# A change to a kernel

A Trainium2 kernel in raw Bass. Each change is traced through the code before it is run; then its result is given, and at the end why.

## The inputs

From the reference program:

~~~python
kernel_name = 'mk_conv_preact_d4_conv_nchw64_r2_ab813c'
~~~

The reference program's inputs, by name, type and shape:

~~~text
x: float32 [16, 32, 32, 32]
L0_conv_codebooks: float32 [8, 512, 32]
L1_conv_w_hidden: float32 [192, 32]
L1_conv_b_hidden: float32 [192]
L1_conv_w_dw: float32 [192, 3, 3]
L1_conv_b_dw: float32 [192]
L1_conv_w_proj: float32 [32, 64]
L1_conv_b_proj: float32 [32]
L1_conv_ln_w: float32 [64]
L1_conv_ln_b: float32 [64]
L2_conv_w_ud: float32 [32, 32, 9]
L2_conv_b_ud: float32 [32]
L2_conv_w_du: float32 [32, 32, 9]
L2_conv_b_du: float32 [32]
L2_conv_w_lr: float32 [32, 32, 9]
L2_conv_b_lr: float32 [32]
L2_conv_w_rl: float32 [32, 32, 9]
L2_conv_b_rl: float32 [32]
L3_conv_w_off: float32 [18, 32, 3, 3]
L3_conv_b_off: float32 [18]
L3_conv_g_gn_off: float32 [18]
L3_conv_b_gn_off: float32 [18]
L3_conv_w_dsc: float32 [32, 32, 9, 1]
L3_conv_b_dsc: float32 [32]
L3_conv_g_gn: float32 [32]
L3_conv_b_gn: float32 [32]
~~~

## The kernel

This version passes the check below. Parts that the changes do not touch are left out, as marked.

~~~python
from contextlib import ExitStack
import concourse.bass as bass
from concourse import mybir
F32 = mybir.dt.float32
BF16 = mybir.dt.bfloat16
F16 = mybir.dt.float16
U32 = mybir.dt.uint32
ALU = mybir.AluOpType
ACT = mybir.ActivationFunctionType
AX_X = mybir.AxisListType.X
P = 128
B, C, H, W = 16, 32, 32, 32
G = P // C
J = B // G
HW = H * W
BANK = 512
EPS = 1e-5
START = 1
NC, K = 8, 512
HALF = HW // 2
# ... lines 21 to 44 left out
def block_l0(nc, ps, X, io, const):
    ident16, iota, eps = const["ident16"], const["iota"], const["eps"]
    minus_iota, one, block_ones = const["minus_iota"], const["one"], const["block_ones"]
    with ExitStack() as ctx:
        def t(name, shape, dt=F32):
            return ctx.enter_context(nc.sbuf_tensor("l0_" + name, shape, dt))
        semaphores = []
        def sem(name):
            semaphores.append(ctx.enter_context(nc.semaphore("l0_" + name)))
            return semaphores[-1]
        res = t("res", [P, UNITS, HALF])
        stats = t("stats", [P, J, 2, 6])
        mv = t("mv", [P, J, 2])
        std = t("std", [P, J])
        rstd = t("rstd", [P, J])
# ... lines 60 to 88 left out
        s_in = sem("in")
# ... lines 90 to 115 left out
        s_off = sem("off_middle")
        s_product = sem("product")
        s_side = sem("side")
        s_sign = sem("sign")
        s_signed = sem("signed")
        s_out = sem("out")
        s_alone = sem("alone")
# ... lines 123 to 485 left out
PATCH = 8
PAIRS = H // PATCH
TOKT = HW // P
HID = 6 * C
QC = 2 * C
PADW = W + 2
TAPROWS = 3 * C + 4
PIX = PATCH * PATCH
PRODS = 4 + 4 * (PIX - 4) // 2
def block_l1(nc, ps, X, io, const):
    ident, eps = const["ident"], const["eps"]
    with ExitStack() as ctx:
        def t(name, shape, dt=F32):
            return ctx.enter_context(nc.sbuf_tensor("l1_" + name, shape, dt))
        semaphores = []
        def sem(name):
            semaphores.append(ctx.enter_context(nc.semaphore("l1_" + name)))
            return semaphores[-1]
        stats = t("stats", [P, J, 2, 6])
        mv = t("mv", [P, J, 2])
        std = t("std", [P, J])
        rstd = t("rstd", [P, J])
# ... lines 508 to 524 left out
        mean = t("mean", [P, TOKT])
# ... lines 526 to 533 left out
        s_in = sem("in")
# ... lines 535 to 538 left out
        s_xn = sem("xn")
# ... lines 540 to 556 left out
        s_out = sem("out")
        s_alone = sem("alone")
# ... lines 559 to 647 left out
            def quarter(j, prev, last):
                for g in range(G):
                    ahead = (g + 1, j) if g + 1 < G else None if last else (0, j + 1)
                    behind = (g - 1, j) if g else None if prev is None else (G - 1, prev)
                    dft(g, j, prev is None)
                    if ahead is not None:
                        conv(*ahead, (0, 1))
                    inverse(g, j)
                    if behind is not None:
                        turn(*behind)
                    if ahead is not None:
                        conv(*ahead, (2, 3))
                    if behind is not None:
                        project(*behind)
# ... lines 662 to 695 left out
            def quarter(j, prev, last):
                for g in range(G):
                    ahead = (g + 1, j) if g + 1 < G else None if last else (0, j + 1)
                    behind = (g - 1, j) if g else None if prev is None else (G - 1, prev)
                    for h in range(2):
                        act.wait_ge(s_dft, START + j * (4 * G) + (4 * g + h + 1))
                        act.wait_ge(s_prod, START + j * (2 * G) + (max(0, 2 * g - 1 + h) if g else 0))
                        nc.scalar.copy(qf[:, h, :], ps[0:PRODS, 2 + 2 * h, :]).then_inc(s_qf, 1)
                    if ahead is not None:
                        copy_qkv(*ahead, (0, 1))
                    if behind is not None:
                        copy_yt(*behind)
                    if ahead is not None:
                        copy_qkv(*ahead, (2,))
                    act.wait_ge(s_ln, START + j * (G * LN_STEPS) + (g * LN_STEPS + 4))
                    nc.scalar.activation(pstd[:], vsum[:], ACT.Sqrt, bias=eps[:],
                                         scale=1.0 / QC).then_inc(s_pstd, 1)
                    if ahead is not None:
                        copy_qkv(*ahead, (3,))
                    if g == 0 and prev is not None:
                        add_bias(prev)
                    if not last:
                        if g == 0:
                            for i in range(G):
                                act.wait_ge(s_xi[i], START + j * (16 * 3) + 16 * 3)
                        for n in range(3 * g, min(3 * g + 3, ACT_TAPS)):
                            lay_tap(nc.scalar.copy, n, j + 1).then_inc(s_xta, 1)
# ... lines 723 to 747 left out
        def _(dve):
            for i, js in enumerate((range(1), range(1, J))):
                for j in js:
                    for h in range(2):
                        at = j * HW + h * HALF
# ... lines 753 to 773 left out
            def add_output(j):
                xj = X[:, bass.ds(j * HW, HW)].rearrange("p (a r b c) -> p b a r c", r=PATCH, b=PAIRS, c=PATCH)
                for u in range(2):
                    dve.wait_ge(s_biased, START + j * 2 + (u + 1))
                    src = biased[:, u, :].rearrange("p (a x r c) -> p x a r c", x=2, r=PATCH, c=PATCH)
                    for x in range(2):
                        nc.vector.tensor_tensor(xj[:, 2 * u + x], xj[:, 2 * u + x], src[:, x],
                                                ALU.add).then_inc(s_out, 1)
            def quarter(j, prev, last):
# ... lines 783 to 822 left out
BLK = W // G
ROW = BLK + 2
SHIFTS = (-1, 0, 1)
STEPS = H - 1
DIRS = 4
def block_l2(nc, ps, X, io, const):
    ident, eps = const["ident"], const["eps"]
    with ExitStack() as ctx:
        def t(name, shape, dt=F32):
            return ctx.enter_context(nc.sbuf_tensor("l2_" + name, shape, dt))
        semaphores = []
        def sem(name):
            semaphores.append(ctx.enter_context(nc.semaphore("l2_" + name)))
            return semaphores[-1]
        stats = t("stats", [P, J, 2, 6])
        mv = t("mv", [P, J, 2])
        std = t("std", [P, J])
        rstd = t("rstd", [P, J])
        xn = t("xn", [P, J, HW])
        rows = t("rows", [P, H, B, ROW])
        columns = t("columns", [P, W, B, ROW])
        wt = t("wt", [P, DIRS, len(SHIFTS), P])
        bias = t("bias", [P, DIRS])
        s_in = sem("in")
# ... lines 847 to 849 left out
        s_xn = sem("xn")
# ... lines 851 to 854 left out
        s_out = sem("out")
# ... lines 856 to 867 left out
        def bank(turn, n, half):
# ... lines 869 to 873 left out
            first = 4 * BLK // 2 * half + n
            return z.rearrange("p (x b y) -> p x b y", x=BLK // 2, b=B), \
                columns[:, first:first + 4 * (BLK // 2 - 1) + 1:4, :, 1:1 + BLK]
        def leave(copy, e, turn, half, wait):
            wait(s_turned, START + 2 * turn + half + 1)
            for n in ((0, 1) if e == "dve" else (2, 3)):
                src, dst = bank(turn, n, half)
# ... lines 881 to 884 left out
        def _(sp):
            sp.dma_start(wt[:], io["l2_w"]).then_inc(s_in, 16)
            sp.dma_start(bias[:], io["l2_b"]).then_inc(s_in, 16)
            sp.wait_ge(s_in, START + 32)
        @block.gpsimd
        def _(pool):
            nc.gpsimd.memset(rows[:], 0.0).then_inc(s_border, 1)
            nc.gpsimd.memset(columns[:], 0.0).then_inc(s_border, 1)
        @block.tensor
        def _(pe):
# ... lines 895 to 898 left out
            for half in range(2):
                pe.wait_ge(s_xn, START + 2 * half + 2)
                for q in range(G):
                    for g in range(G):
                        image = xn[part(g), 2 * half:2 * half + 2].rearrange("p j (y x q) -> p q j y x", q=G, x=BLK)
                        mm = move(2 * g + half, g, q, image[:, q])
                mm.then_inc(s_turned, 1)
            for e in s_left:
                pe.wait_ge(s_left[e], START + 4)
            pe.wait_ge(s_in, START + 32)
            def step(d, i, parity, n):
# ... lines 910 to 914 left out
                for k, shift in enumerate(SHIFTS):
                    mm = pe.matmul(z, wt[:, d, k, :], line(d, previous(d, i), shift), start=False,
                                   stop=(k == len(SHIFTS) - 1))
                mm.then_inc(s_z, 1)
# ... lines 919 to 921 left out
            for half in range(2):
                for r in range(G):
                    for q in range(G):
                        at = 1 + BLK // 2 * half
                        mm = move(2 * q + half, q, r, rows[part(q), r::4, :, at:at + BLK // 2].rearrange("p y b x -> p x b y"))
                mm.then_inc(s_turned, 1)
# ... lines 928 to 932 left out
            for half in range(2):
                for g in range(G):
                    for r in range(G):
                        b = J * g + 2 * half
                        mm = move(2 * r + half, r, g, columns[part(r), :, b:b + 2, 1:1 + BLK].rearrange("p x j y -> p j y x"))
                mm.then_inc(s_turned, 1)
        @block.scalar
        def _(act):
            act.wait_ge(s_gn, START + 3 * J)
            nc.scalar.activation(std[:], mv[:, :, 1], ACT.Sqrt, bias=eps[:]).then_inc(s_std, 1)
            act.wait_ge(s_border, START + 2)
            for turn in range(2):
                for half in range(2):
                    leave(nc.scalar.copy, "act", turn, half, act.wait_ge)
        @block.vector
        def _(dve):
            dve.sem_inc(s_line, 1)
            for j in range(J):
                for h in range(2):
                    at = j * HW + h * HALF
                    nc.vector.bn_stats(stats[:, j, h, :], X[:, at:at + HALF]).then_inc(s_gn, 1)
            dve.wait_ge(s_gn, START + 2 * J)
            for j in range(J):
                nc.vector.bn_aggr(mv[:, j, :], stats[:, j]).then_inc(s_gn, 1)
            dve.wait_ge(s_std, START + 1)
            nc.vector.reciprocal(rstd[:], std[:]).then_inc(s_gn, 1)
            dve.wait_ge(s_gn, START + 3 * J + 1)
            for j in range(J):
                nc.vector.tensor_scalar(xn[:, j, :], X[:, j * HW:(j + 1) * HW], mv[:, j, 0:1], rstd[:, j:j + 1],
                                        ALU.subtract, ALU.mult).then_inc(s_xn, 1)
# ... lines 963 to 965 left out
            def step(d, i, parity, n):
# ... lines 967 to 969 left out
                nc.vector.scalar_tensor_tensor(out=row, in0=z, scalar=bias[:, d:d + 1], in1=row,
                                               op0=ALU.add, op1=ALU.max).then_inc(s_line, 1)
# ... lines 972 to 978 left out
                dve.wait_ge(s_left[e], START + 8)
            for d in range(2, DIRS):
                scan(dve, d, step)
            for half in range(2):
                dve.wait_ge(s_turned, START + 4 + half + 1)
                for r in range(G):
                    xj = X[:, HW * 2 * half:HW * (2 * half + 2)].rearrange("p (j y r x) -> p r j y x", j=2, r=G, x=W)
                    src = ps[:, 2 * r + half, :].rearrange("p (j y x) -> p j y x", j=2, x=W)
                    nc.vector.tensor_tensor(xj[:, r], xj[:, r], src, ALU.add).then_inc(s_out, 1)
            dve.wait_ge(s_out, START + 2 * G)
SNAKE = 9
MID = SNAKE // 2
EPITCH = W + 2 * MID
# ... lines 992 to 1023 stand in the diff
        semaphores = []
        def sem(name):
            semaphores.append(ctx.enter_context(nc.semaphore("l3_" + name)))
            return semaphores[-1]
        xstats = t("xstats", [P, J, 2, 6])
        xmv = t("xmv", [P, J, 2])
        std = t("std", [P, J])
# ... lines 1031 to 1059 stand in the diff
        s_gavg = [sem("gavg_off"), sem("gavg_out")]
        s_gstd = [sem("gstd_off"), sem("gstd_out")]
        s_off = sem("off")
        s_cum = sem("cum")
# ... lines 1064 to 1086 stand in the diff
                    sp.dma_start(out[J * g + j].rearrange("c h w -> c (h w)"),
                                 X[C * g:C * g + C, HW * j:HW * (j + 1)]).then_inc(s_store, 16)
# ... lines 1089 to 1238 stand in the diff
        def _(pool):
# ... lines 1240 to 1264 stand in the diff
                for j in js:
                    for h in range(2):
                        at = j * HW + h * HALF
                        nc.vector.bn_stats(xstats[:, j, h, :], X[:, at:at + HALF]).then_inc(s_gn[i], 1)
                dve.wait_ge(s_gn[i], START + 2 * len(js))
                for j in js:
                    nc.vector.bn_aggr(xmv[:, j, :], xstats[:, j]).then_inc(s_gn[i], 1)
                dve.wait_ge(s_std, START + i + 1)
                nc.vector.reciprocal(rstd[:, js.start:js.stop], std[:, js.start:js.stop]).then_inc(s_gn[i], 1)
# ... lines 1274 to 1360 stand in the diff
def dft_matrices(np):
    y, x = np.divmod(np.arange(PIX), PATCH)
    fa, fb, fc, seen = [], [], [], set()
    for v in range(PATCH):
        for u in range(PATCH):
            if (v, u) in seen:
                continue
            mirror = (-v % PATCH, -u % PATCH)
            seen |= {(v, u), mirror}
            angle = 2 * np.pi * ((v * y + u * x) % PATCH) / PATCH
            re, im = np.cos(angle), -np.sin(angle)
            if mirror == (v, u):
                fa, fb, fc = fa + [re], fb + [re], fc + [re / PIX]
# ... lines 1374 to 1379 left out
def lay_out(inputs, np):
# ... lines 1381 to 1383 left out
    a["codes"] = np.ascontiguousarray(books.reshape(NC, 2 * CHUNKS, P, C).transpose(2, 0, 1, 3))
# ... lines 1385 to 1408 left out
    taps = np.array([[inside[ky:ky + H, kx:kx + W] for ky in range(3)] for kx in range(3)] + [np.ones((3, H, W))])
# ... lines 1410 to 1428 left out
    a["l2_b"] = np.stack([np.tile(np.asarray(inputs["L2_conv_b_" + n]), G) for n in names], axis=1)
    def blocks(w, taps):
        m = np.zeros((G, C, taps, G, C), f)
        for g in range(G):
            m[g, :, :, g, 0:w.shape[0]] = w.transpose(1, 2, 0)
        return m.reshape(P, taps, P)
    def column(v):
        m = np.zeros((G, C), f)
        m[:, 0:len(v)] = v
        return m.reshape(P)
    g_in = {n: np.asarray(inputs["L3_conv_" + n]) for n in
            ("w_off", "b_off", "g_gn_off", "b_gn_off", "w_dsc", "b_dsc", "g_gn", "b_gn")}
    a["l3_w_off"] = blocks(g_in["w_off"][:OFFC].reshape(OFFC, C, 9), 9)
    a["l3_w_dsc"] = blocks(g_in["w_dsc"].reshape(C, C, SNAKE), SNAKE)
    a["l3_cols"] = np.stack([column(g_in["b_off"][:OFFC]), column(g_in["g_gn_off"][:OFFC]),
                             column(g_in["b_gn_off"][:OFFC]), column(g_in["b_dsc"]), column(g_in["g_gn"]),
                             column(g_in["b_gn"])], axis=1)
    sums = np.zeros((G, C, len(POINTS), G, C), f)
    for c, k in enumerate(POINTS):
        for i in range(k, MID) if k < MID else range(MID + 1, k + 1):
            for g in range(G):
                sums[g, i, c, g, :] = 1
# ... lines 1451 to 1456 stand in the diff
    with ExitStack() as ctx:
        def t(name, shape, dt=F32):
            return ctx.enter_context(nc.sbuf_tensor(name, shape, dt))
        X = t("X", [P, J * HW])
        ps = ctx.enter_context(nc.psum_tensor("ps", [P, 8, BANK], F32))
        const = {name: t("c_" + name, list(io[name].shape), io[name].dtype) for name in CONSTS}
        block_l0(nc, ps, X, io, const)
        block_l1(nc, ps, X, io, const)
        block_l2(nc, ps, X, io, const)
        block_l3(nc, ps, X, io, const, out)
def kernel(**inputs):
    import numpy as np
# ... lines 1469 to 1472 left out
    io = {n: nc.dram_tensor("in_" + n, a.shape, mybir.dt.from_np(a.dtype), kind="ExternalInput").ap()
          for n, a in arrays.items()}
    out = nc.dram_tensor("out", (B, C, H, W), F32, kind="ExternalOutput").ap()
    build_program(nc, io, out)
    r = run_bass_kernel_spmd(nc, [{"in_" + n: a for n, a in arrays.items()}], core_ids=[0])
    return r.results[0]["out"]
~~~

## The check

Each version is built for the chip and then run in the instruction-level simulator with its race detector on. The run must end, and the outputs must be finite and agree with the reference within bounds. A version can fail by a data race, a semaphore race, a deadlock, NaN or inf, wrong values, a read of memory that it has not written, or a refusal by the build. The simulator fills memory that was never written with NaN and refuses most reads of bytes that still belong to an earlier tile. The race detector takes semaphore waits and drains, with what follows from them, as order. Queue order serves between TensorE's matmuls and transposes, except in the row-tile case below; on another engine it does not order a compute instruction's write after an earlier compute instruction's read, whatever the distance. It also counts as data races, when nothing orders them, two engines on one PSUM bank and 32-partition quadrant, reads included; two matmuls from different row tiles of one tiling mode into one bank and quadrant; and two Pool instructions in which different Q7 cores both read or both write the same 16 partitions, the cores being counted from each operand's start partition. A wait on an engine's compute instruction covers its earlier compute instructions. Most reads of SBUF or PSUM bytes last written under another tensor's name are refused, padding included.

## Change 1, to the kernel above

~~~diff
--- before.py
+++ after.py
@@ -992,32 +992,25 @@
 OFFC = SNAKE + 1
 POINTS = [k for d in range(1, MID + 1) for k in (MID - d, MID + d)]
 ITEMS = [(k, m) for k in POINTS for m in range(abs(k - MID))]
-RING = 6
-OWN_SLOTS = (2, 3, 4, 5, 6, 7, 8, 9)
-AVERAGES = (0, 1)
-ACT_SLOTS = (1, 5, 7)
-DVE_PARTS = (1, 3, 5)
-CONV_SLOTS = {0: (0, 0, 5), 1: (0, 5, 9), 2: (1, 0, 5), 3: (1, 5, 9)}
-AVERAGES_OFF = (4, 5)
-ACT_OFF = (5, 9, 14, 16)
-DVE_OFF = (9, 11, 14)
-ADD_SLOT = 7
-def l3_schedule():
-    operands, used = [], {}
-    n = 0
-    while n < len(ITEMS):
-        k, m = ITEMS[n]
-        both = n + 1 < len(ITEMS) and ITEMS[n + 1][0] == k
-        operands.append((k, n, n + 1 if both else None))
-        used[n] = len(operands)
-        if both:
-            used[n + 1] = len(operands)
-        n += 2 if both else 1
-    return operands, used
+NI, NP = len(ITEMS), len(POINTS)
+NT = 2 * NI
+PASSES = 2 * J
+ROWS = H // 2
+TERMS, SUMS, RAMPS, CUMS = 6, 6, 3, 2
+SIDE, CUM, RAMP, ACC = 0, 1, 3, 6
+PARTIALS = 2 * C
+FIRST_OF = [next(n for n, it in enumerate(ITEMS) if it[0] == k) for k in POINTS]
+LAST_OF = [max(n for n, it in enumerate(ITEMS) if it[0] == k) for k in POINTS]
+RAMP_OF = {}
+for _n, (_k, _m) in enumerate(ITEMS):
+    for _e in range(2):
+        if _m:
+            RAMP_OF[2 * _n + _e] = len(RAMP_OF)
+NR = len(RAMP_OF)
+TERM_OF = {q: t for t, q in RAMP_OF.items()}
+OWN = ((0, 1), (2, 3), (4, 5), (6, 7), (8,))
 def block_l3(nc, ps, X, io, const, out):
     eps = const["eps"]
-    operands, used = l3_schedule()
-    quads = [(n, n2) for _, n, n2 in operands if n2 is not None]
     with ExitStack() as ctx:
         def t(name, shape, dt=F32):
             return ctx.enter_context(nc.sbuf_tensor("l3_" + name, shape, dt))
@@ -1031,29 +1024,33 @@
         rstd = t("rstd", [P, J])
         xe = t("xe", [P, J, EPITCH, EPITCH])
         down = t("down", [P, J, EPITCH - 1, EPITCH])
+        bend = t("bend", [P, J, EPITCH - 2, EPITCH])
         w_off = t("w_off", [P, 9, P])
         w_dsc = t("w_dsc", [P, SNAKE, P])
-        sums = t("sums", [P, len(POINTS), P])
+        sums = t("sums", [P, NP, P])
         cols = t("cols", [P, 6])
         avg = t("avg", [P, 2, P])
         minus = t("minus", [P, MID])
+        stack = t("stack", [P, PARTIALS])
         raw = t("raw", [P, 2, HW])
         stats = t("stats", [P, 2, 2, 6])
         mv = t("mv", [P, 2, 2])
         gstat = t("gstat", [P, 2, 8])
-        off = t("off", [P, J * HW])
-        ramp = t("ramp", [P, 4, HW])
+        off = t("off", [P, 2, HW])
         y = t("y", [P, HW])
         xz = t("xz", [P, J, H + 2, PADW])
-        term = t("term", [P, 4, HW])
-        isum = t("isum", [P, RING, HW])
+        term = t("term", [P, TERMS, HALF])
+        isum = t("isum", [P, SUMS, HALF])
+        partial = t("partial", [P, 2, HALF])
         s_in = sem("in")
         s_border = sem("border")
         s_gn = [sem("gn_first"), sem("gn_rest")]
         s_std = sem("std")
-        s_xn = sem("xn")
+        s_xz = sem("xz")
+        s_xe = sem("xe")
         s_edge = sem("edge")
-        s_dy = sem("dy")
+        s_down = sem("down")
+        s_bend = sem("bend")
         s_conv = sem("conv")
         s_raw = [sem("raw_off"), sem("raw_out")]
         s_gs = [sem("gs_off"), sem("gs_out")]
@@ -1064,23 +1061,24 @@
         s_ramp = sem("ramp")
         s_term = sem("term")
         s_sum = sem("sum")
-        s_quad = sem("quad")
         s_used = sem("used")
+        s_partial = sem("partial")
+        s_joined = sem("joined")
         s_y = sem("y")
         s_out = sem("out")
         s_store = sem("store")
-        s_alone = sem("alone")
         GS = 9
-        NI, NO, NQ = len(ITEMS), len(operands), len(quads)
-        first = {k: next(n for n, it in enumerate(ITEMS) if it[0] == k) for k in POINTS}
+        LOADS3 = 7
+        def grid(ap):
+            return ap.rearrange("p (y x) -> p y x", x=W)
         prime(nc, semaphores)
         block = ctx.enter_context(nc.Block())
         @block.sync
         def _(sp):
-            for dst, name in ((w_off, "l3_w_off"), (w_dsc, "l3_w_dsc"), (sums, "l3_sums"), (cols, "l3_cols"),
-                              (avg, "l3_avg"), (minus, "l3_minus")):
+            for dst, name in ((w_off, "l3_w_off"), (avg, "l3_avg"), (cols, "l3_cols"), (sums, "l3_sums"),
+                              (minus, "l3_minus"), (w_dsc, "l3_w_dsc"), (stack, "l3_stack")):
                 sp.dma_start(dst[:], io[name]).then_inc(s_in, 16)
-            sp.wait_ge(s_in, START + 16 * 6)
+            sp.wait_ge(s_in, START + 16 * LOADS3)
             for j in range(J):
                 sp.wait_ge(s_out, START + j + 1)
                 for g in range(G):
@@ -1089,150 +1087,195 @@
             sp.wait_ge(s_store, START + 16 * G * J)
         @block.tensor
         def _(pe):
-            pe.wait_ge(s_in, START + 16 * 6)
+            pe.wait_ge(s_in, START + 16 * LOADS3)
             def group_average(norm, j, a):
-                pe.wait_ge(s_gs[norm], START + j * GS + (3 if a == 0 else 5))
-                pe.matmul(ps[:, 1 - norm, a:a + 1], avg[:, norm, :],
+                pe.wait_ge(s_gs[norm], START + j * GS + (3 if a == 0 else 6))
+                pe.matmul(ps[:, SIDE, a:a + 1], avg[:, norm, :],
                           mv[:, norm, 0:1] if a == 0 else gstat[:, norm, 1:2],
                           start=True, stop=True).then_inc(s_gavg[norm], 1)
-            def offset_conv(j, h, first_tap=0, end=9):
-                if first_tap == 0:
-                    pe.wait_ge(s_raw[0], START + j * 2 + (h + 1))
-                for n in range(first_tap, end):
+            def offset_conv(j, h, taps):
+                for n in taps:
                     ky, kx = divmod(n, 3)
-                    rows = xz[:, bass.ds(j, 1), ky + H // 2 * h:ky + H // 2 * (h + 1), kx:kx + W]
-                    mm = pe.matmul(ps[:, 1, :].rearrange("p (y x) -> p y x", x=W), w_off[:, n, :],
-                                   rows.rearrange("p j y x -> p (j y) x"),
+                    mm = pe.matmul(grid(ps[:, SIDE, :]), w_off[:, n, :],
+                                   xz[:, j, ky + ROWS * h:ky + ROWS * (h + 1), kx:kx + W],
                                    start=(n == 0), stop=(n == 8))
-                if end == 9:
+                if taps[-1] == 8:
                     mm.then_inc(s_conv, 1)
-            def running_sum(c, j):
-                if c >= 2:
-                    pe.wait_ge(s_ramp, START + j * (2 * NI) + 2 * (first[POINTS[c - 2]] + abs(POINTS[c - 2] - MID)))
-                for h in range(2):
-                    mm = pe.matmul(ps[:, 2 + 2 * (c % 2) + h, :], sums[:, c, :],
-                                   off[:, bass.ds(j * HW + h * HALF, HALF)], start=True, stop=True)
-                mm.then_inc(s_cum, 1)
-            def quarter(j, prev, last):
-                def own_rows(k):
-                    for h in range(2):
-                        rows = xe[:, bass.ds(j, 1), MID + H // 2 * h:MID + H // 2 * (h + 1), k:k + W]
-                        if k == 0:
-                            pe.wait_ge(s_raw[1], START + j * 2 + h)
-                        pe.matmul(ps[:, 6 + h, :].rearrange("p (y x) -> p y x", x=W), w_dsc[:, k, :],
-                                  rows.rearrange("p j y x -> p (j y) x"),
-                                  start=(k == 0), stop=False, skip_group_check=True)
-                running_sum(2, j)
-                own_rows(0)
-                done = 3
-                for q, (k, n, n2) in enumerate(operands):
-                    if not last and q >= NO - 2:
-                        c = q - (NO - 2)
-                        pe.wait_ge(s_ramp, START + j * (2 * NI) + 2 * (NI if c == 1 else first[POINTS[-1]]))
-                        pe.wait_ge(s_off, START + j + 2)
-                        running_sum(c, j + 1)
-                    c = POINTS.index(k)
-                    while done < min(c + 3, len(POINTS)):
-                        running_sum(done, j)
-                        done += 1
-                    if n2 is None:
-                        pe.wait_ge(s_sum, START + j * NI + (n + 1))
-                    else:
-                        pe.wait_ge(s_quad, START + j * NQ + (quads.index((n, n2)) + 1))
-                    for h in range(2):
-                        mm = pe.matmul(ps[:, 6 + h, :], w_dsc[:, k, :],
-                                       isum[:, n % RING, HALF * h:HALF * (h + 1)],
-                                       start=False, stop=(q == NO - 1), skip_group_check=True)
-                    mm.then_inc(s_used, 1)
-                    if prev is not None and q in AVERAGES:
-                        group_average(1, prev, AVERAGES.index(q))
-                    if q in OWN_SLOTS:
-                        own_rows(1 + OWN_SLOTS.index(q))
-                    if not last and q in CONV_SLOTS:
-                        offset_conv(j + 1, *CONV_SLOTS[q])
-                    if not last and q in AVERAGES_OFF:
-                        group_average(0, j + 1, AVERAGES_OFF.index(q))
-            pe.wait_ge(s_xn, START + 1)
+            def running_sum(p, c):
+                j, h = divmod(p, 2)
+                n = p * NP + c
+                if c == 0:
+                    pe.wait_ge(s_off, START + j + 1)
+                if n >= CUMS:
+                    before, point = divmod(n - CUMS, NP)
+                    pe.wait_ge(s_term, START + before * NT + 2 * FIRST_OF[point] + 2)
+                    if LAST_OF[point] > FIRST_OF[point]:
+                        pe.wait_ge(s_ramp, START + before * NR + RAMP_OF[2 * LAST_OF[point] + 1] + 1)
+                pe.matmul(ps[:, CUM + n % CUMS, :], sums[:, c, :], off[:, j % 2, HALF * h:HALF * (h + 1)],
+                          start=True, stop=True).then_inc(s_cum, 1)
+            def accumulate(operands, first, last):
+                for q, (k, values) in enumerate(operands):
+                    for r in range(2):
+                        rows = slice(PARTIALS * r, PARTIALS * (r + 1))
+                        mm = pe.matmul(grid(ps[PARTIALS * q:PARTIALS * (q + 1), ACC + r, :]), w_dsc[rows, k, rows],
+                                       values(rows), start=first, stop=last, skip_group_check=True)
+                return mm
+            def terms(p, i):
+                pe.wait_ge(s_sum, START + p * NI + 2 * i + 2)
+                if i == 0 and p:
+                    pe.wait_ge(s_partial, START + 2 * p)
+                operands = [(ITEMS[n][0], lambda rows, b=(p * NI + n) % SUMS: grid(isum[rows, b, :]))
+                            for n in (2 * i, 2 * i + 1)]
+                accumulate(operands, i == 0, i == NI // 2 - 1).then_inc(s_used, 1)
+            def own_rows(p, o):
+                j, h = divmod(p, 2)
+                at = MID + ROWS * h
+                accumulate([(k, lambda rows, k=k: xe[rows, j, at:at + ROWS, k:k + W]) for k in OWN[o]], False, False)
+            def join(p):
+                pe.wait_ge(s_partial, START + 2 * p + 2)
+                for r in range(2):
+                    mm = pe.matmul(ps[PARTIALS * r:PARTIALS * (r + 1), SIDE, :], stack[:], partial[:, r, :],
+                                   start=True, stop=True, skip_group_check=True)
+                mm.then_inc(s_joined, 1)
+            pe.wait_ge(s_xz, START + 1)
             for h in range(2):
-                offset_conv(0, h)
-            pe.wait_ge(s_xn, START + 2 * J)
+                if h:
+                    pe.wait_ge(s_raw[0], START + h)
+                offset_conv(0, h, range(9))
+            pe.wait_ge(s_raw[0], START + 2)
             for a in range(2):
                 group_average(0, 0, a)
-            pe.wait_ge(s_off, START + 1)
-            pe.wait_ge(s_edge, START + 4 * J)
-            running_sum(0, 0)
-            running_sum(1, 0)
-            quarter(0, None, False)
-            with pe.Fori(0, J - 2) as prev:
-                quarter(prev + 1, prev, False)
-            quarter(J - 1, J - 2, True)
+            for c in range(CUMS):
+                running_sum(0, c)
+            pe.wait_ge(s_edge, START + 4)
+            for p in range(PASSES):
+                j, h = divmod(p, 2)
+                for i in range(NI // 2):
+                    for c in range(CUMS, NP):
+                        if LAST_OF[c - CUMS] // 2 == i:
+                            running_sum(p, c)
+                    if p + 1 < PASSES:
+                        for c in range(CUMS):
+                            if LAST_OF[NP - CUMS + c] // 2 == i:
+                                running_sum(p + 1, c)
+                    terms(p, i)
+                    if h == 0 and i == 0 and j:
+                        pe.wait_ge(s_edge, START + 4 * (j + 1))
+                    if i in (4, 5, 6, 7, 8):
+                        own_rows(p, i - 4)
+                    if h == 0 and j:
+                        if i == 1:
+                            join(p - 1)
+                        if i == 3:
+                            group_average(1, j - 1, 0)
+                        if i == 4:
+                            group_average(1, j - 1, 1)
+                    if h == 0 and j + 1 < J and 5 <= i < 8:
+                        if i == 5:
+                            pe.wait_ge(s_xz, START + j + 2)
+                            if j:
+                                pe.wait_ge(s_gstd[1], START + j)
+                            else:
+                                pe.wait_ge(s_gstd[0], START + 1)
+                        offset_conv(j + 1, 0, range(3 * (i - 5), 3 * (i - 4)))
+                    if h == 1 and j + 1 < J:
+                        if i < 3:
+                            if i == 0:
+                                pe.wait_ge(s_raw[0], START + 2 * (j + 1) + 1)
+                            offset_conv(j + 1, 1, range(3 * i, 3 * (i + 1)))
+                        if i == 4:
+                            group_average(0, j + 1, 0)
+                        if i == 5:
+                            group_average(0, j + 1, 1)
+                    if h == 1 and i == 7:
+                        if j + 1 < J:
+                            pe.wait_ge(s_gstd[0], START + j + 2)
+                        else:
+                            pe.wait_ge(s_gstd[1], START + j)
+                        join(p - 1)
+            pe.wait_ge(s_raw[1], START + PASSES - 1)
+            join(PASSES - 1)
             for a in range(2):
                 group_average(1, J - 1, a)
         @block.scalar
         def _(act):
-            for norm in range(2):
-                act.sem_inc(s_raw[norm], 1)
             for i, js in enumerate((range(1), range(1, J))):
                 act.wait_ge(s_gn[i], START + 3 * len(js))
                 nc.scalar.activation(std[:, js.start:js.stop], xmv[:, js.start:js.stop, 1], ACT.Sqrt,
                                      bias=eps[:]).then_inc(s_std, 1)
-            act.wait_ge(s_in, START + 16 * 6)
+            act.wait_ge(s_in, START + 16 * LOADS3)
             def copy_raw(norm, j, h):
                 if norm == 0:
                     act.wait_ge(s_conv, START + j * 2 + (h + 1))
-                    if h == 0:
+                    if j and h == 0:
                         act.wait_ge(s_off, START + j)
-                elif h == 0:
-                    act.wait_ge(s_used, START + j * NO + NO)
-                nc.scalar.activation(raw[:, norm, HALF * h:HALF * (h + 1)],
-                                     ps[:, 6 + h if norm else 1, :], ACT.Identity,
+                else:
+                    act.wait_ge(s_joined, START + j * 2 + (h + 1))
+                    if j and h == 0:
+                        act.wait_ge(s_y, START + j)
+                nc.scalar.activation(raw[:, norm, HALF * h:HALF * (h + 1)], ps[:, SIDE, :], ACT.Identity,
                                      bias=cols[:, 3 * norm:3 * norm + 1]).then_inc(s_raw[norm], 1)
             def group_std(norm, j):
                 act.wait_ge(s_gavg[norm], START + j * 2 + 2)
-                nc.scalar.activation(gstat[:, norm, 2:3], ps[:, 1 - norm, 1:2], ACT.Sqrt,
+                nc.scalar.activation(gstat[:, norm, 2:3], ps[:, SIDE, 1:2], ACT.Sqrt,
                                      bias=eps[:]).then_inc(s_gstd[norm], 1)
             def offsets(j):
                 act.wait_ge(s_gs[0], START + j * GS + GS)
-                nc.scalar.activation(off[:, bass.ds(j * HW, HW)], raw[:, 0, :], ACT.Tanh,
+                if j >= 2:
+                    act.wait_ge(s_cum, START + (2 * j - 2) * NP)
+                nc.scalar.activation(off[:, j % 2, :], raw[:, 0, :], ACT.Tanh,
                                      bias=gstat[:, 0, 5:6], scale=gstat[:, 0, 4:5]).then_inc(s_off, 1)
             def output(j):
                 act.wait_ge(s_gs[1], START + j * GS + GS)
+                if j:
+                    act.wait_ge(s_out, START + j)
                 nc.scalar.activation(y[:], raw[:, 1, :], ACT.Relu, bias=gstat[:, 1, 5:6],
                                      scale=gstat[:, 1, 4:5]).then_inc(s_y, 1)
+            def copy_partial(p):
+                act.wait_ge(s_used, START + (p + 1) * (NI // 2))
+                if p:
+                    act.wait_ge(s_joined, START + p)
+                for r in range(2):
+                    nc.scalar.copy(partial[:, r, :], ps[:, ACC + r, :]).then_inc(s_partial, 1)
             for h in range(2):
                 copy_raw(0, 0, h)
             group_std(0, 0)
             offsets(0)
-            def quarter(j, prev, last):
+            for p in range(PASSES):
+                j, h = divmod(p, 2)
                 for n, (k, m) in enumerate(ITEMS):
-                    c = POINTS.index(k)
-                    act.wait_ge(s_cum, START + j * len(POINTS) + (c + 1))
-                    for e, sign in enumerate((1.0, -1.0)):
-                        act.wait_ge(s_term, START + j * (2 * NI) + max(0, 2 * n + e - 3))
-                        b = 2 + 2 * (c % 2)
-                        nc.scalar.activation(ramp[:, (2 * n + e) % 4, :],
-                                             ps[:, b:b + 2, :].rearrange("p b f -> p (b f)"), ACT.Relu,
-                                             bias=minus[:, m:m + 1], scale=sign).then_inc(s_ramp, 1)
-                    if prev is not None:
-                        if n == ACT_SLOTS[0]:
-                            for h in range(2):
-                                copy_raw(1, prev, h)
-                        if n == ACT_SLOTS[1]:
-                            group_std(1, prev)
-                        if n == ACT_SLOTS[2]:
-                            output(prev)
-                    if not last and n in ACT_OFF[:2]:
-                        copy_raw(0, j + 1, ACT_OFF.index(n))
-                    if not last and n == ACT_OFF[2]:
-                        group_std(0, j + 1)
-                    if not last and n == ACT_OFF[3]:
-                        offsets(j + 1)
-            quarter(0, None, False)
-            with act.Fori(0, J - 2) as prev:
-                quarter(prev + 1, prev, False)
-            quarter(J - 1, J - 2, True)
-            for h in range(2):
-                copy_raw(1, J - 1, h)
+                    if m:
+                        c = POINTS.index(k)
+                        act.wait_ge(s_cum, START + p * NP + (c + 1))
+                        for e, sign in enumerate((1.0, -1.0)):
+                            q = p * NR + RAMP_OF[2 * n + e]
+                            if q >= RAMPS:
+                                before, of = divmod(q - RAMPS, NR)
+                                act.wait_ge(s_term, START + before * NT + TERM_OF[of] + 1)
+                            nc.scalar.activation(ps[:, RAMP + q % RAMPS, :], ps[:, CUM + (p * NP + c) % CUMS, :],
+                                                 ACT.Relu, bias=minus[:, m:m + 1], scale=sign).then_inc(s_ramp, 1)
+                    if n == 0 and p:
+                        copy_partial(p - 1)
+                    if h == 0 and j:
+                        if n == 3:
+                            copy_raw(1, j - 1, 1)
+                        if n == 10:
+                            group_std(1, j - 1)
+                        if n == 13:
+                            output(j - 1)
+                    if h == 0 and j + 1 < J and n == 18:
+                        copy_raw(0, j + 1, 0)
+                    if h == 1 and j + 1 < J:
+                        if n == 7:
+                            copy_raw(0, j + 1, 1)
+                        if n == 13:
+                            group_std(0, j + 1)
+                        if n == 15:
+                            offsets(j + 1)
+                    if h == 1 and n == 17:
+                        copy_raw(1, j, 0)
+            copy_partial(PASSES - 1)
+            copy_raw(1, J - 1, 1)
             group_std(1, J - 1)
             output(J - 1)
         @block.gpsimd
@@ -1240,25 +1283,46 @@
             nc.gpsimd.memset(xz[:, 0], 0.0).then_inc(s_border, 1)
             nc.gpsimd.memset(xz[:, 1:], 0.0).then_inc(s_border, 1)
             a, b = MID, MID + W
-            with pool.Fori(0, J) as j:
-                image = xe[:, bass.ds(j, 1)].rearrange("p j y x -> p (j y) x")
+            def extend(j):
+                image = xe[:, j]
                 edges = [(image[:, a:b, 0:a], image[:, a:b, a:a + 1].to_broadcast([P, H, MID])),
                          (image[:, a:b, b:], image[:, a:b, b - 1:b].to_broadcast([P, H, MID])),
                          (image[:, 0:a, :], image[:, a:a + 1, :].to_broadcast([P, MID, EPITCH])),
                          (image[:, b:, :], image[:, b - 1:b, :].to_broadcast([P, MID, EPITCH]))]
-                pool.wait_ge(s_xn, START + j * 2 + 2)
-                pool.sem_inc(s_alone, 1)
+                pool.wait_ge(s_xe, START + j + 1)
                 for i, (dst, src) in enumerate(edges):
                     if i == 2:
                         pool.wait_ge(s_edge, START + j * 4 + 2)
-                        pool.sem_inc(s_alone, 1)
                     nc.gpsimd.tensor_copy(dst, src).then_inc(s_edge, 1)
-            with pool.Fori(0, J) as j:
+            def slope(j):
+                pool.wait_ge(s_edge, START + j * 4 + 4)
+                nc.gpsimd.tensor_tensor(down[:, j], xe[:, j, 1:, :], xe[:, j, :-1, :],
+                                        ALU.subtract).then_inc(s_down, 1)
+            def bow(j):
+                pool.wait_ge(s_down, START + j + 1)
+                nc.gpsimd.tensor_tensor(bend[:, j], down[:, j, 1:, :], down[:, j, :-1, :],
+                                        ALU.subtract).then_inc(s_bend, 1)
+            for j in range(J):
+                extend(j)
+                if j == 0:
+                    slope(0)
+                    bow(0)
+            for p in range(PASSES):
+                j, h = divmod(p, 2)
                 for n in range(NI):
-                    pool.wait_ge(s_term, START + j * (2 * NI) + (2 * n + 2))
-                    pool.wait_ge(s_used, START + j * NO + (used[n - RING] if n >= RING else 0))
-                    nc.gpsimd.tensor_tensor(isum[:, n % RING, :], term[:, 2 * n % 4, :],
-                                            term[:, (2 * n + 1) % 4, :], ALU.subtract).then_inc(s_sum, 1)
+                    pool.wait_ge(s_term, START + p * NT + (2 * n + 2))
+                    it = p * NI + n
+                    if it >= SUMS:
+                        pool.wait_ge(s_used, START + (it - SUMS) // 2 + 1)
+                    t0 = (p * NT + 2 * n) % TERMS
+                    nc.gpsimd.tensor_tensor(isum[:, it % SUMS, :], term[:, t0, :], term[:, t0 + 1, :],
+                                            ALU.add).then_inc(s_sum, 1)
+                    if j + 1 < J and n == 3:
+                        slope(j + 1) if h == 0 else bow(j + 1)
+                    if h == 0 and j and n == 17:
+                        pool.wait_ge(s_y, START + j)
+                        xj = X[:, (j - 1) * HW:j * HW]
+                        nc.gpsimd.tensor_tensor(xj, xj, y[:], ALU.add).then_inc(s_out, 1)
         @block.vector
         def _(dve):
             for i, js in enumerate((range(1), range(1, J))):
@@ -1274,87 +1338,92 @@
                 dve.wait_ge(s_gn[i], START + 3 * len(js) + 1)
                 dve.wait_ge(s_border, START + i + 1)
                 for j in js:
-                    for dst in (xz[:, j, 1:H + 1, 1:W + 1], xe[:, j, MID:MID + H, MID:MID + W]):
-                        nc.vector.tensor_scalar(dst, X[:, j * HW:(j + 1) * HW].rearrange("p (y x) -> p y x", x=W),
-                                                xmv[:, j, 0:1], rstd[:, j:j + 1], ALU.subtract,
-                                                ALU.mult).then_inc(s_xn, 1)
-            dve.wait_ge(s_in, START + 16 * 6)
-            def group_norm(norm, j, parts=(0, 1, 2)):
-                def after(n):
-                    dve.wait_ge(s_gs[norm], START + j * GS + n)
+                    for dst, done in ((xz[:, j, 1:H + 1, 1:W + 1], s_xz), (xe[:, j, MID:MID + H, MID:MID + W], s_xe)):
+                        nc.vector.tensor_scalar(dst, grid(X[:, j * HW:(j + 1) * HW]), xmv[:, j, 0:1],
+                                                rstd[:, j:j + 1], ALU.subtract, ALU.mult).then_inc(done, 1)
+            dve.wait_ge(s_in, START + 16 * LOADS3)
+            def moments(norm, j, h):
+                dve.wait_ge(s_raw[norm], START + j * 2 + (h + 1))
+                nc.vector.bn_stats(stats[:, norm, h, :], raw[:, norm, HALF * h:HALF * (h + 1)]).then_inc(s_gs[norm], 1)
+                if h == 1:
+                    dve.wait_ge(s_gs[norm], START + j * GS + 2)
+                    nc.vector.bn_aggr(mv[:, norm, :], stats[:, norm]).then_inc(s_gs[norm], 1)
+            def spread_of(norm, j):
                 g = gstat[:, norm, :]
-                mean, var = ps[:, 1 - norm, 0:1], mv[:, norm, 1:2]
-                if 0 in parts:
-                    for h in range(2):
-                        dve.wait_ge(s_raw[norm], START + j * 2 + (h + 2))
-                        nc.vector.bn_stats(stats[:, norm, h, :],
-                                           raw[:, norm, HALF * h:HALF * (h + 1)]).then_inc(s_gs[norm], 1)
-                    after(2)
-                    dve.sem_inc(s_alone, 1)
-                    nc.vector.bn_aggr(mv[:, norm, :], stats[:, norm]).then_inc(s_gs[norm], 1)
-                if 1 in parts:
-                    dve.wait_ge(s_gavg[norm], START + j * 2 + 1)
-                    nc.vector.tensor_tensor(g[:, 0:1], mv[:, norm, 0:1], mean, ALU.subtract).then_inc(s_gs[norm], 1)
-                    after(4)
-                    nc.vector.scalar_tensor_tensor(out=g[:, 1:2], in0=g[:, 0:1], scalar=g[:, 0:1], in1=var,
-                                                   op0=ALU.mult, op1=ALU.add).then_inc(s_gs[norm], 1)
-                if 2 in parts:
-                    dve.wait_ge(s_gstd[norm], START + j + 1)
-                    nc.vector.reciprocal(g[:, 3:4], g[:, 2:3]).then_inc(s_gs[norm], 1)
-                    after(6)
-                    nc.vector.tensor_tensor(g[:, 4:5], g[:, 3:4], cols[:, 3 * norm + 1:3 * norm + 2],
-                                            ALU.mult).then_inc(s_gs[norm], 1)
-                    after(7)
-                    nc.vector.tensor_tensor(g[:, 6:7], g[:, 4:5], mean, ALU.mult).then_inc(s_gs[norm], 1)
-                    after(8)
-                    nc.vector.tensor_tensor(g[:, 5:6], cols[:, 3 * norm + 2:3 * norm + 3], g[:, 6:7],
-                                            ALU.subtract).then_inc(s_gs[norm], 1)
-            with dve.Fori(0, J) as j:
-                image = xe[:, bass.ds(j, 1)].rearrange("p j y x -> p (j y) x")
-                dve.wait_ge(s_edge, START + j * 4 + 4)
-                nc.vector.tensor_tensor(down[:, bass.ds(j, 1)].rearrange("p j y x -> p (j y) x"),
-                                        image[:, 1:, :], image[:, :-1, :], ALU.subtract).then_inc(s_dy, 1)
-            group_norm(0, 0)
-            dve.wait_ge(s_dy, START + J)
-            def add_output(j):
-                xj = X[:, bass.ds(j * HW, HW)]
-                dve.wait_ge(s_y, START + j + 1)
-                nc.vector.tensor_tensor(xj, xj, y[:], ALU.add).then_inc(s_out, 1)
-            def quarter(j, prev, last):
-                rows = down[:, bass.ds(j, 1)].rearrange("p j y x -> p (j y) x")
-                def add_quad(i):
-                    n, n2 = quads[i]
-                    dve.wait_ge(s_sum, START + j * NI + (n2 + 1))
-                    nc.vector.tensor_tensor(isum[:, n % RING, :], isum[:, n % RING, :],
-                                            isum[:, n2 % RING, :], ALU.add).then_inc(s_quad, 1)
-                added = 0
+                dve.wait_ge(s_gavg[norm], START + j * 2 + 1)
+                nc.vector.tensor_scalar(g[:, 7:8], ps[:, SIDE, 0:1], -1.0, None, ALU.mult).then_inc(s_gs[norm], 1)
+                dve.wait_ge(s_gs[norm], START + j * GS + 4)
+                nc.vector.tensor_scalar(g[:, 0:1], mv[:, norm, 0:1], g[:, 7:8], None, ALU.add).then_inc(s_gs[norm], 1)
+                dve.wait_ge(s_gs[norm], START + j * GS + 5)
+                nc.vector.tensor_scalar(g[:, 1:2], g[:, 0:1], g[:, 0:1], mv[:, norm, 1:2],
+                                        ALU.mult, ALU.add).then_inc(s_gs[norm], 1)
+            def gain_of(norm, j):
+                g = gstat[:, norm, :]
+                dve.wait_ge(s_gstd[norm], START + j + 1)
+                nc.vector.reciprocal(g[:, 3:4], g[:, 2:3]).then_inc(s_gs[norm], 1)
+                dve.wait_ge(s_gs[norm], START + j * GS + 7)
+                nc.vector.tensor_scalar(g[:, 4:5], g[:, 3:4], cols[:, 3 * norm + 1:3 * norm + 2], None,
+                                        ALU.mult).then_inc(s_gs[norm], 1)
+                dve.wait_ge(s_gs[norm], START + j * GS + 8)
+                nc.vector.tensor_scalar(g[:, 5:6], g[:, 4:5], g[:, 7:8], cols[:, 3 * norm + 2:3 * norm + 3],
+                                        ALU.mult, ALU.add).then_inc(s_gs[norm], 1)
+            for h in range(2):
+                moments(0, 0, h)
+            spread_of(0, 0)
+            gain_of(0, 0)
+            for p in range(PASSES):
+                j, h = divmod(p, 2)
                 for n, (k, m) in enumerate(ITEMS):
-                    for e, at in enumerate((MID + m, MID - m - 1)):
-                        q = 2 * n + e
-                        dve.wait_ge(s_ramp, START + j * (2 * NI) + (q + 1))
-                        dve.wait_ge(s_sum, START + j * NI + max(0, n - 1))
-                        nc.vector.scalar_tensor_tensor(
-                            out=term[:, q % 4, :].rearrange("p (y x) -> p y x", x=W),
-                            in0=ramp[:, q % 4, :].rearrange("p (y x) -> p y x", x=W), scalar=1.0,
-                            in1=rows[:, at:at + H, k:k + W], op0=ALU.min, op1=ALU.mult).then_inc(s_term, 1)
-                    while added < NQ and quads[added][1] <= n - 2:
-                        add_quad(added)
-                        added += 1
-                    if prev is not None and n in DVE_PARTS:
-                        group_norm(1, prev, (DVE_PARTS.index(n),))
-                    if prev is not None and n == ADD_SLOT:
-                        add_output(prev)
-                    if not last and n in DVE_OFF:
-                        group_norm(0, j + 1, (DVE_OFF.index(n),))
-                while added < NQ:
-                    add_quad(added)
-                    added += 1
-            quarter(0, None, False)
-            with dve.Fori(0, J - 2) as prev:
-                quarter(prev + 1, prev, False)
-            quarter(J - 1, J - 2, True)
-            group_norm(1, J - 1)
-            add_output(J - 1)
+                    c = POINTS.index(k)
+                    if n == 0 and h == 0:
+                        dve.wait_ge(s_down, START + j + 1)
+                    if m == 1 and n == FIRST_OF[2] + 1 and h == 0:
+                        dve.wait_ge(s_bend, START + j + 1)
+                    for e in range(2):
+                        q = p * NT + 2 * n + e
+                        if m == 0:
+                            dve.wait_ge(s_cum, START + p * NP + (c + 1))
+                        else:
+                            dve.wait_ge(s_ramp, START + p * NR + RAMP_OF[2 * n + e] + 1)
+                        if q >= TERMS:
+                            dve.wait_ge(s_sum, START + (q - TERMS) // 2 + 1)
+                        dst = grid(term[:, q % TERMS, :])
+                        if m == 0:
+                            at = MID - e + ROWS * h
+                            nc.vector.scalar_tensor_tensor(
+                                out=dst, in0=grid(ps[:, CUM + (p * NP + c) % CUMS, :]), scalar=0.0,
+                                in1=down[:, j, at:at + ROWS, k:k + W], op0=ALU.min if e else ALU.max,
+                                op1=ALU.mult).then_inc(s_term, 1)
+                        else:
+                            at = MID + (-m if e else m) - 1 + ROWS * h
+                            nc.vector.scalar_tensor_tensor(
+                                out=dst, in0=grid(ps[:, RAMP + (p * NR + RAMP_OF[2 * n + e]) % RAMPS, :]), scalar=1.0,
+                                in1=bend[:, j, at:at + ROWS, k:k + W], op0=ALU.mult,
+                                op1=ALU.mult).then_inc(s_term, 1)
+                    if h == 0 and j:
+                        if n == 4:
+                            moments(1, j - 1, 1)
+                        if n == 8:
+                            spread_of(1, j - 1)
+                        if n == 11:
+                            gain_of(1, j - 1)
+                    if h == 0 and j + 1 < J and n == 19:
+                        moments(0, j + 1, 0)
+                    if h == 1 and j + 1 < J:
+                        if n == 8:
+                            moments(0, j + 1, 1)
+                        if n == 11:
+                            spread_of(0, j + 1)
+                        if n == 14:
+                            gain_of(0, j + 1)
+                    if h == 1 and n == 18:
+                        moments(1, j, 0)
+            moments(1, J - 1, 1)
+            spread_of(1, J - 1)
+            gain_of(1, J - 1)
+            dve.wait_ge(s_y, START + J)
+            xj = X[:, (J - 1) * HW:J * HW]
+            nc.vector.tensor_tensor(xj, xj, y[:], ALU.add).then_inc(s_out, 1)
             dve.wait_ge(s_out, START + J)
 CONSTS = ["ident", "ident16", "iota", "eps", "minus_iota", "one", "block_ones", "part_mask", "minus_tiny"]
 INPUTS = len(CONSTS) + 1
@@ -1451,6 +1520,7 @@
     a["l3_sums"] = sums.reshape(P, len(POINTS), P)
     at = np.arange(P)
     a["l3_avg"] = np.stack([(at[:, None] // n == at[None, :] // n).astype(f) / f(n) for n in (2, 4)], axis=1)
+    a["l3_stack"] = np.tile(np.eye(PARTIALS, dtype=f), (2, 1))
     a["l3_minus"] = np.tile(-np.arange(MID, dtype=f)[None], (P, 1))
     return {n: np.ascontiguousarray(v) for n, v in a.items()}
 def build_program(nc, io, out):
~~~

### Trace

1. The diff, hunk by hunk.
 - Constants: the schedule tables go. New are NI, NP, NT, PASSES=8, bank bases SIDE=0, CUM=1, RAMP=3, ACC=6, and rings TERMS=6, SUMS=6, RAMPS=3, CUMS=2.
 - Tiles: `bend`, `stack` and `partial` are added. `off`, `term` and `isum` shrink, and `ramp` leaves SBUF for PSUM.
 - Semaphores: s_xn splits into s_xz and s_xe, s_dy becomes s_down, s_quad and s_alone go, and s_bend, s_partial and s_joined arrive.
 - SP: seven loads instead of six.
 - TensorE: 64-row tiles into banks 6 and 7, `join` into bank 0, running sums into banks 1 and 2.
 - ScalarE: ramps go from a CUM bank to a RAMP bank; `copy_partial` is new.
 - Pool: `slope`, `bow`, sums by ALU.add, and the output add for earlier images.
 - VectorE: m=0 terms read the CUM bank, m>0 terms read the RAMP bank; the group norm is split up.
 - Host: `l3_stack` is added.

2. Tables by hand. POINTS = 3,5,2,6,1,7,0,8. ITEMS has 1+1+2+2+3+3+4+4 = 20 entries, so NI=20, NP=8, NT=40. FIRST_OF = 0,1,2,4,6,9,12,16 and LAST_OF = 0,1,3,5,8,11,15,19. Twelve items have m>0, so NR=24: RAMP_OF[6]=0, [7]=1 (item 3), [10]=2, [11]=3 (item 5).

3. Does the new interpolation keep the values? The old form sums min(relu(s-m),1)·down[MID+m]. The new one is max(s,0)·down[MID] plus relu(s-m)·(down[MID+m]-down[MID+m-1]), and bend[MID+m-1] is that difference; `at = MID + m - 1` agrees. On the negative side, min(s,0)·down[MID-1] plus relu(-s-m)·bend[MID-m-1] equals the old subtraction, and Pool now adds. The sums agree.

4. Are the 64-row tiles legal? `accumulate` writes `ps[64q:64q+64, ACC + r, :]` from rows 64r. Row tile 0 uses only bank 6 and row tile 1 only bank 7, so two row tiles never meet in one bank. For i=0 both q use start=True, but in different quadrants, and the Trainium skill's PSUM page limits a first-matmul clear to the quadrants written. `own_rows` with start=False comes at i=4..8, and stop falls at i=9. `join` with two stacked 64-wide identities adds both q halves. This closes.

5. Space and first writes. In bytes per partition: `off` -8192, `ramp` -16384, `term` -4096, `isum` -12288, `partial` +4096, `bend` 4·38·40·4 = +24320, `stack` +256. The total falls. `stack` comes by DMA, and TensorE waits for 1+16·7. `partial` is filled whole by two copies before s_partial reaches 2p+2. `bend` is written by Pool after s_down, and VectorE waits on s_bend before its first m>0 item, n = FIRST_OF[2]+1 = 3. Nothing unwritten is read here.

6. Are CUM banks refilled safely? `running_sum(0, 2)` has n=2, so before=0 and point=0; it waits for s_term ≥ START+2, which is item 0's pair. `running_sum(0, 4)` takes point 2: s_term ≥ START+6 and s_ramp ≥ START+RAMP_OF[7]+1 = START+2. Both readers of the bank are waited for before TensorE overwrites it. A middle case, p=1 c=0, has n=8, point 6: s_term ≥ START+26 and s_ramp ≥ START+RAMP_OF[31]+1. That closes TensorE against its readers.

7. Are the two readers of a CUM bank ordered against each other? ScalarE: `nc.scalar.activation(ps[:, RAMP + q % RAMPS, :], ps[:, CUM + (p * NP + c) % CUMS, :]`. VectorE for m=0: `in0=grid(ps[:, CUM + (p * NP + c) % CUMS, :])`. Take p=0, point c=2 (k=2), bank CUM+0 = 1.
 - ScalarE skips items 0, 1 and 2 because m=0. At n=3 it waits `s_cum >= START + 3`. For q=0 the test `if q >= RAMPS` is false, so there is no s_term wait. It reads bank 1 over all 128 partitions.
 - VectorE at n=2 waits `s_cum >= START + 3`, for q=4 and 5 (below TERMS, so no s_sum wait), and reads bank 1 over all 128 partitions.
 Both are released by the same increment. s_term was waited for by TensorE before running_sum(0,2), but only to 2, so VectorE's terms 4 and 5 are not covered.

8. Could an indirect chain close step 7? ScalarE's earlier work in this block is the two `std` activations, copy_raw, group_std and offsets(0), all upstream of the running sums. No wait in it covers VectorE's terms 4 or 5. In the other direction, VectorE at n=2 waits only on s_cum; its first s_ramp wait is at n=3. Neither side waits on the other.
 The next point repeats it: c=3, bank 2, VectorE terms 8 and 9 at n=4 against ramp q=2 at n=5, again without an s_term wait. Ramp q=3 waits only TERM_OF[0]+1 = 7, short of terms 8 and 9. A later point: c=4, VectorE terms 12 and 13 at n=6, ramp q=4 waits TERM_OF[1]+1 = 8. Also open.

9. Does a read against a read matter? The check counts two engines on one bank and 32-partition quadrant, reads included, and the Trainium skill's PSUM page reports ScalarE reading beside VectorE reading as a collision with wrong data. The old code kept ramps in SBUF and let ScalarE alone read the running sums.

10. The other shared banks. RAMP banks: ScalarE writes q after the s_term of ramp q-3, and VectorE reads after s_ramp. SIDE: ScalarE's group_std follows s_gavg 2, which needs s_gs step 6, later than VectorE's only read of bank 0 at step 4. ACC: s_used and s_partial pass it back and forth. These hold.

11. A deadlock early on? In p=0, PE's i=0 needs terms of items 0 and 1, which need the cums already issued and Pool's `down`; i=1 needs items 2 and 3, fed by cum 2 and ramps 0 and 1. No cycle appears there, so execution reaches step 7's pair.

12. Weighing: the arithmetic, tile positions and ring reuse close. The unordered ScalarE and VectorE reads of one CUM bank exist on every schedule and come at the first point with m=1. The forecast is a data race through a PSUM bank conflict.

Verdict before the run: it fails with a data race (chance of passing: 8 in 100).

### Result

The version failed with a data race.

~~~text
PsumBankConflict: PSUM bank conflict (core 0): Activation READ(ps) and the earlier DVE READ(ps) both use PSUM bank 1, partitions 0-31, and nothing orders them: the earlier instruction is DVE instruction #3562 and engine Activation is only synchronized with DVE instructions through #3558.
Prior Instruction I-14478 : DVE TensorScalarPtr wait:S[l3_cum]>=4 out=[dt.float32@l3_term_set+2560:[[3072, 128], [1, 512]]] in=[dt.float32@ps_set+512:[[4096, 128], [1, 512]], 0, dt.float32@l3_down_set+122:[[6240, 128], [40, 16], [1, 32]]] op0=AluOpType.min reverse0=False op1=AluOpType.mult reverse1=False apply_transpose=False is_tensor_scalar_addr=False is_scalar_tensor_tensor=True is_tensor_tensor_scan=False negate_second_output=False  update:S[l3_term]++1
Current Instruction I-13317 : ACT Activation wait:S[l3_cum]>=4 out=[dt.float32@ps_set+1536:[[4096, 128], [1, 512]]] in=[dt.float32@ps_set+512:[[4096, 128], [1, 512]], dt.float32@l3_minus_set+1:[[4, 128], [1, 1]], 1, 0] func=ActivationFunctionType.Relu  update:S[l3_ramp]++1
~~~

## Trying a fix

Step 7 found this. DVE #3562, `l3_term_set+2560`, is term q=5 (item 2, `ALU.min`); the Activation writing `ps_set+1536` (bank 3) is ramp q=0 of item 3. Both wait `l3_cum` >= 4 and read bank 1. ScalarE must wait for both m=0 terms at every such point.

~~~diff
--- before.py
+++ after.py
@@ -1248,4 +1248,5 @@
                         c = POINTS.index(k)
                         act.wait_ge(s_cum, START + p * NP + (c + 1))
+                        act.wait_ge(s_term, START + p * NT + 2 * FIRST_OF[c] + 2)
                         for e, sign in enumerate((1.0, -1.0)):
                             q = p * NR + RAMP_OF[2 * n + e]
~~~

Each ramp now follows both VectorE reads of its running sum, in every pass, and TensorE already waits for both readers before a refill. The new risk is a cycle: a ramp of item n waits for an earlier item's m=0 terms, which read no ramp, and the ramps and group-norm inputs that VectorE needs before them ScalarE has already issued, so none appears. No storage or increment changes. What remains is a second fault in the large change that this conflict hid. Chance of passing: 86 in 100.

The patched version passed the check.

The pass confirms the added `s_term` wait, and the forecast's second fault did not appear; the patched version was not run on a chip. It cures the fault: the wait orders the two readers of each running-sum bank. ScalarE can no longer start any ramp of a point before VectorE has finished that point's m=0 terms. The rest of the change stays, and the printed lines show no other place to mend.

## Why change 1 failed

The deciding rule is the check's: two engines on one PSUM bank and 32-partition quadrant need an order even when both only read. The Trainium skill's PSUM page agrees: overlapping ScalarE and VectorE reads there raise the collision error and return wrong data, so a run on a chip can go wrong too (not run). Before the change ScalarE alone read the running sums and left its ramps in SBUF for VectorE.

The trace in hindsight. Step 7 decided it by naming the pair; step 8 excluded an indirect order, and step 9 supplied the read-against-read rule.

The run of the failing version settles step 7. The repeats listed in step 8, at c=3 and c=4, are not named by its message; the patched version covers them with the same `s_term` wait, applied to every item with m>0. Step 11 examined only the opening of the first pass. The patched version keeps all the failing version's waits, adds one and runs to the end, so no deadlock lay behind the race in the simulator.

To carry over. When a change makes ScalarE and VectorE both read one PSUM bank and quadrant, check that one read is ordered after the other, by a direct wait or through a chain of waits: a shared wait on the producer does not order the two reads against each other, and they collide if they overlap.
